# A change to a kernel

A Trainium2 kernel in raw Bass. Each change is traced through the code before it is run; then its result is given, and at the end why.

## The inputs

From the reference program:

~~~python
kernel_name = 'mk_conv_preact_d1_conv_nhwc384_839e98'
_drawn_inputs = setup_inputs
def setup_inputs(seed: int = 0):
    np.random.seed(seed)
    _w = jnp.asarray
    def _rec_inputs():
        import jax
        import jax.numpy as jnp
        _gk = jax.random.key(seed)
        x = -0.000357 + 1 * jax.random.normal(jax.random.fold_in(_gk, 1), (16, 56, 56, 384), jnp.float32)
        return x
    x = _rec_inputs()
    def _L0_conv_setup():
        import jax, jax.numpy as jnp
        import numpy as np
        WS = 7
        HEADS = 12
        HEAD_DIM = 32
        EMBED = 384
        SHIFTED = True
        DISP = WS // 2
        N = WS * WS
        NEG = float('-inf')
        def _shift_masks():
            ul = np.zeros((N, N), np.float32)
            ul[-DISP * WS:, :-DISP * WS] = NEG
            ul[:-DISP * WS, -DISP * WS:] = NEG
            lr = np.zeros((WS, WS, WS, WS), np.float32)
            lr[:, -DISP:, :, :-DISP] = NEG
            lr[:, :-DISP, :, -DISP:] = NEG
            lr = lr.reshape(N, N)
            return (ul, lr)
        def _rel_indices():
            idx = np.array([[x, y] for x in range(WS) for y in range(WS)])
            rel = idx[None, :, :] - idx[:, None, :] + WS - 1
            return rel
        key = jax.random.key(seed)
        k1, k2, k3, k4, k5 = jax.random.split(key, 5)
        B, H, W = (16, 56, 56)
        x = jax.random.normal(k1, (B, H, W, EMBED), jnp.float32)
        w_qkv = jax.random.normal(k2, (3 * HEADS * HEAD_DIM, EMBED), jnp.float32) * 0.02
        pos_emb = jax.random.normal(k3, (2 * WS - 1, 2 * WS - 1), jnp.float32)
        w_out = jax.random.normal(k4, (EMBED, HEADS * HEAD_DIM), jnp.float32) * 0.02
        b_out = jax.random.normal(k5, (EMBED,), jnp.float32) * 0.02
        return {'x': x, 'w_qkv': w_qkv, 'pos_emb': pos_emb, 'w_out': w_out, 'b_out': b_out}
    _L0_conv_all = _L0_conv_setup()
    _L0_conv_in = {k: v for k, v in _L0_conv_all.items() if k in ('w_qkv', 'pos_emb', 'w_out', 'b_out', )}
    del _L0_conv_all
    return {
        "x": x,
        "L0_conv_w_qkv": _L0_conv_in["w_qkv"],
        "L0_conv_pos_emb": _L0_conv_in["pos_emb"],
        "L0_conv_w_out": _L0_conv_in["w_out"],
        "L0_conv_b_out": _L0_conv_in["b_out"],
    }
def setup_inputs(seed=0):
    import zlib
    import numpy as np
    out = dict(_drawn_inputs(seed))
    spreads = {}
    factors = {'L0_conv_b_out': 2.851}
    for name, (base, spread) in spreads.items():
        noise = np.random.default_rng([zlib.crc32(name.encode()), seed]).standard_normal(out[name].shape)
        drawn = base * np.exp(spread * noise) if base else spread * noise
        out[name] = jnp.asarray(drawn.astype(out[name].dtype))
    for name, factor in factors.items():
        out[name] = (out[name] * factor).astype(out[name].dtype)
    return out
~~~

## The kernel

This version passes the check below. Parts that the changes do not touch are left out, as marked.

~~~python
from contextlib import ExitStack
from dataclasses import dataclass
import numpy as np
import concourse.bass as bass
from concourse import mybir
B, H, W, C = 16, 56, 56, 384
WS, HEADS, HD = 7, 12, 32
DISP = WS // 2
N = WS * WS
NW = W // WS
ROWS = B * (H // WS)
PAIRS = NW // 2
PT = 2 * N
RT = NW * N
HH = HEADS // 2
PAD = 64
KC = C // 128
GROUPS = 32
GC = C // GROUPS
EPS = 1e-5
TALL = WS - DISP
BIG = 1e30
SP_, SLABS, ST = 112, 4, 7
# ... lines 24 to 30 stand in the diff
for _name, _n in CONSTS:
    CONST_AT[_name] = (_at, _at + _n)
    _at += _n
CONST_COLS = _at
BIAS_ROWS, MASK_ROWS, MAX_ROWS = (0, 64), (49, 50, 51, 125, 126), (52, 113)
def place(kind, r, wc):
    if kind == 0:
        return r * 2 * WS + wc
    return wc * TALL + r if r < TALL else 2 * WS * TALL + wc * DISP + (r - TALL)
def constants():
# ... lines 41 to 56 stand in the diff
        t["flip"][N - 1 - tok, w * PAD + tok] = 1
        t["eye"][w * PAD + tok, tok] = 1
        t["window"][w * PAD:(w + 1) * PAD, w] = 1
    for at in BIAS_ROWS:
        t["picks"][tok, at + N - 1 - tok] = 1
    for row, pattern in zip(MASK_ROWS, (np.ones(N), right, ~right, low, ~low)):
        t["patterns"][:N, row] = BIG * pattern
    t["own_head"][:] = 1
    for at in MAX_ROWS:
# ... lines 66 to 90 left out
def need(eng, sem, value):
    if isinstance(value, int) and value <= 0:
        return
    eng.wait_ge(sem, value)
# ... lines 95 to 103 left out
LEAD = 4
BN_SPREAD, BN_EARLY = [7, 3, 1, 5, 7, 3, 1, 5], [11, 8, 5, 8, 0, 0, 0, 0]
PARTS = IMG_ROWS // 2
STAT_PART = PARTS - 2
@dataclass(frozen=True)
class Tick:
    image: object
    part: int
    @property
    def n(self):
        return self.image * PARTS + self.part
    @property
    def known(self):
        return isinstance(self.image, int)
    @property
    def first(self):
        return self.known and self.n == 0
    @property
    def last(self):
        return self.known and self.n == LAST
    @property
    def measures(self):
        return not (self.known and self.image == B - 1)
    @property
    def finishes(self):
        return self.part == STAT_PART and self.measures
    @property
    def back(self):
        return Tick(self.image, self.part - 1) if self.part else Tick(self.image - 1, PARTS - 1)
# ... lines 133 to 138 stand in the diff
def units_in(tk, ks=range(8)):
    return [u for k in ks for part in step_units(tk, k) for u in part]
PRO_UNITS = 12 + 2 + 2 + 3 + 13
IMAGE_UNITS = sum(len(units_in(Tick(0, part))) for part in range(PARTS))
# ... lines 143 to 156 left out
def build(nc, x, w_qkv, pos, w_out, b_out, const, y):
    fp32, f16, bf16, i32 = mybir.dt.float32, mybir.dt.float16, mybir.dt.bfloat16, mybir.dt.int32
    ALU, ACT, AX = mybir.AluOpType, mybir.ActivationFunctionType, mybir.AxisListType
# ... lines 160 to 162 left out
    with ctx:
        def sb(name, shape, dt):
            return ctx.enter_context(nc.sbuf_tensor(name, shape, dt))
        def sem(name):
            return ctx.enter_context(nc.semaphore(name))
        cst = sb("cst", [128, CONST_COLS], fp32)
        def const_of(name, rows=128):
            a, b = CONST_AT[name]
# ... lines 171 to 187 stand in the diff
        sg = sb("sg", [128, 3], fp32)
        sc = sb("sc", [128, 8], fp32)
# ... lines 190 to 211 left out
        rs2 = sb("rs2", [128, GROUPS], fp32)
        spread = sb("spread", [128, KC, GROUPS], fp32)
# ... lines 214 to 220 stand in the diff
        qk = sb("qk", [128, 4, KC, RT], f16)
        stack = sb("stack", [96, 2, 4, 2, KC, RT], f16)
        vh = sb("vh", [128, 2, PAIRS, HEADS, HD + 1], f16)
        vl = sb("vl", [128, 2, PAIRS, HEADS, HD], f16)
# ... lines 225 to 228 left out
        pf = sb("pf", [128, HEADS, N], fp32)
        ph = sb("ph", [128, HEADS, 2 * PAD], f16)
# ... lines 231 to 238 stand in the diff
        ps_post = ctx.enter_context(nc.psum_tensor("ps_post", [128, 512], fp32))
        ps_pj = [ctx.enter_context(nc.psum_tensor(f"ps_pj{i}", [128, 512], fp32)) for i in range(2)]
        rows_out = ps_sa[:, :, HH * N:(HH + 1) * N]
        pv_out = ps_pv[:, 0:HEADS * (HD + 1)].rearrange("p (h d) -> p h d", h=HEADS)
        at_out = ps_post[:, 0:KC * 128].rearrange("p (c n) -> p c n", c=KC)
# ... lines 244 to 251 left out
        s_bn = sem("slab_measured")
        s_fz = sem("statistics_step")
# ... lines 254 to 260 stand in the diff
        s_xh = sem("x_high_written")
        s_xl = sem("x_low_written")
        s_xb = sem("residual_made")
# ... lines 264 to 274 left out
        s_pl = [sem("probabilities_low_first"), sem("probabilities_low_second")]
        s_pv = sem("attended_in_psum")
        s_rv = sem("sums_inverted")
        s_av = sem("attended_normalized")
# ... lines 279 to 290 stand in the diff
            before = 10 + 20 * tk.n + 10 * (k // 4)
            return before + [u for u in ROW_UNITS if u[0] != "x"].index((kind, i))
        def x_units(tk, k, c):
            return 6 + 6 * tk.n + 3 * (k // 4) + c
        def x_free(tk, odd):
# ... lines 296 to 305 stand in the diff
                c0 = 2 * WS * pair + DISP
                pieces.append((0, split, dram[bass.ds(row_a, na), c0:c0 + 2 * WS, :]))
                pieces.append((split, PT, dram[bass.ds(row_b, nb), c0:c0 + 2 * WS, :]))
            else:
                c0, k = 2 * WS * pair + DISP, 2 * WS - DISP
                pieces.append((0, k * na, dram[bass.ds(row_a, na), c0:W, :].rearrange("r c f -> c r f")))
                pieces.append((k * na, split, dram[bass.ds(row_a, na), 0:DISP, :].rearrange("r c f -> c r f")))
# ... lines 313 to 323 stand in the diff
            return tk.image, first + DISP, after
        def ahead(tk):
            return Tick(tk.ahead_image, (tk.part + 1) % PARTS)
        def bias_kind(tk, odd, pair):
# ... lines 328 to 331 left out
        def _(sp):
            sp.dma_start(cst[:, :], const[:, :]).then_inc(s_const, 16)
            sp.dma_start(wnat[:, :, :], w_qkv.rearrange("(a p) c -> p a c", p=128)).then_inc(s_const, 16)
            sp.dma_start(wonat[:, :, :], w_out.rearrange("(a p) c -> p a c", p=128)).then_inc(s_const, 16)
            sp.dma_start(brow[:, :], b_out.rearrange("(a c) -> a c", a=1)).then_inc(s_const, 16)
            def slab(img, s, b):
                sp.dma_start(sx[:, b, :, :], xt[img, :, s * ST:(s + 1) * ST, :]).then_inc(s_slab[b], 16)
            slab(0, 0, 0)
            slab(0, 1, 1)
            sp.wait_ge(s_init, 1)
            row = 2 * WS - 1
            for r in range(WS):
                windows = bass.AP(pos.tensor, r * row, [[1, WS], [row, WS], [1, WS]])
                for at in (0, 64):
                    q = at + r * WS
                    sp.dma_start(bn[q:q + WS, :].rearrange("p (r c) -> p r c", r=WS), windows).then_inc(s_const, 16)
# ... lines 348 to 354 stand in the diff
                sp.wait_ge(s_bn, s - 1)
                slab(0, s, s % 2)
            sp.wait_ge(s_bn, SLABS - 1)
            slab(1, 0, 0)
            sp.wait_ge(s_bn, SLABS)
            slab(1, 1, 1)
            def reach(sem, value):
                if not (isinstance(value, int) and value <= 0):
                    sp.wait_ge(sem, value)
                    sp.sem_inc(s_reached, 1)
            def stack_row(b, done_units, free):
                reach(s_pjr, done_units)
                reach(s_st, free)
                for part, (kp, qp) in enumerate(((K_HIGH, Q_HIGH), (K_HIGH, Q_LOW), (K_LOW, Q_HIGH))):
                    to = slice(32 * part, 32 * part + 32)
                    for g in range(4):
                        sp.dma_start(stack[to, b, g, :, :, :],
                                     qk[32 * g:32 * g + 32, kp:qp + 1:qp - kp, :, :]).then_inc(s_stack[b], 16)
            stack_row(0, ROW_FIRST + ROW_UNITS.index(("k", KC - 1)) + 1, 0)
            def reload(tk, j):
# ... lines 375 to 385 stand in the diff
                n = tk.n
                for k in range(8):
                    odd, p, t = k // 4, k % 4, 8 * n + k
                    if k == 5 and tk.measures:
                        reach(s_bn, SLABS + 1 + n)
# ... lines 391 to 417 stand in the diff
            nc.gpsimd.memset(xh[:, :, :, :, :], 0.0).then_inc(s_init, 1)
            nc.gpsimd.memset(xl[:, :, :, :, :], 0.0).then_inc(s_init, 1)
# ... lines 420 to 423 left out
            for w in range(2):
                nc.gpsimd.memset(ph[:, :, w * PAD + N:(w + 1) * PAD], 1.0).then_inc(s_init, 1)
            pool.wait_ge(s_pre, 3)
            nc.gpsimd.partition_all_reduce(gmax[:, :], amax[:, :], 128, RMAX).then_inc(s_gmax, 1)
            def x_low(unit, index, slot, b, c, used):
                pool.wait_ge(s_pjr, unit)
                pool.wait_ge(s_xh, index + 1)
# ... lines 431 to 449 stand in the diff
                need(pool, s_pv, t)
                nc.gpsimd.tensor_tensor(pl[PAD:, :, PAD:PAD + N], pf[PAD:, :, :], ph[PAD:, :, PAD:PAD + N],
                                        ALU.subtract).then_inc(s_pl[1], 1)
# ... lines 453 to 456 left out
            def step(tk):
                n = tk.n
                for k in range(8):
# ... lines 460 to 462 left out
                    nc.gpsimd.tensor_tensor(
                        rb[:, :, :, :], tq[:, :, :].unsqueeze(2).broadcast_to([128, 2, HH, N]),
                        const_of("own_head").unsqueeze(1).unsqueeze(3).broadcast_to([128, 2, HH, N]),
                        ALU.mult).then_inc(s_rb, 1)
                    if not (tk.first and k < 1):
                        split_probabilities(t - 1, t + 1)
# ... lines 469 to 482 stand in the diff
                act.wait_ge(s_pj, unit)
                if kind == "v":
                    need(act, s_pv, p_free)
                    nc.scalar.activation(vh[:, b, i, :, 0:HD], ps_pj[bank][:, 0:C].rearrange("p (h d) -> p h d", h=HEADS),
                                         ACT.Copy).then_inc(s_hi, 1)
                else:
                    need(act, stack_sem, stack_need)
                    nc.scalar.activation(qk[:, K_HIGH if kind == "k" else Q_HIGH, i, :], ps_pj[bank][:, 0:RT],
                                         ACT.Copy).then_inc(s_hi, 1)
            def x_high(unit, slot, b, c, used):
                act.wait_ge(s_pjr, unit)
                need(act, s_pj, used)
                nc.scalar.activation(xh[:, b, c, :, 0:N], xn[:, slot, :, :], ACT.Copy).then_inc(s_xh, 1)
# ... lines 496 to 513 left out
            def x_highs(tk, k):
                for at, kind, c in x_before(tk, k):
                    odd = at // 4
                    x_high(unit_count(tk, at, kind, c), c, odd, c, x_free(tk, odd))
            def step(tk):
                for k in range(8):
# ... lines 520 to 525 stand in the diff
                        units(tk, k, 0)
                    shift_rows(t)
                    if not (tk.first and k < 1):
                        probabilities_high(t - 1)
                    if not (tk.last and k >= 4):
                        x_highs(tk, k)
# ... lines 532 to 540 stand in the diff
                nc.scalar.activation(tq[:, :, :], rows_out, ACT.Copy).then_inc(s_tc, 1)
            def probabilities(t):
# ... lines 543 to 556 left out
            def image(m):
                for part in range(PARTS):
                    step(Tick(m, part))
            for m in range(B):
                image(m)
            end = 8 * (LAST + 1)
            probabilities(end - 1)
            attended_high(end - 3)
# ... lines 565 to 570 stand in the diff
            def pre(ins):
                made[0] += 1
                ins.then_inc(s_pre, 1)
                dve.wait_ge(s_pre, made[0])
            def measure(slab_slot, groups, done, b=0):
                for g in groups:
                    last = nc.vector.bn_stats(st6[:, slab_slot, g, :], sx[:, b, :, g * GC:(g + 1) * GC])
                if done:
                    last.then_inc(s_bn, 1)
# ... lines 580 to 582 left out
            dve.wait_ge(s_const, 16 * (4 + 2 * WS))
            nc.vector.tensor_reduce(amax[:, 0:1], wnat[:, :, :], AX.XY, ALU.max, apply_absolute_value=True).then_inc(s_pre, 1)
# ... lines 585 to 602 left out
            pre(nc.vector.tensor_copy(bt[:, :, :].rearrange("p a b -> p (a b)"), const_of("mask_rows")))
            for w in range(2):
                cols = slice(w * PAD, w * PAD + N)
                for part, at in ((bhi, 0), (blo, 64)):
                    nc.vector.tensor_copy(bt[at:at + N, :, cols],
                                          part[at:at + N, :].unsqueeze(1).broadcast_to([N, 4, N])).then_inc(s_bias, 1)
            for hh in range(2):
                nc.vector.scalar_tensor_tensor(mt[:, hh, :], const_of("picks"), p2[:, 2:3], const_of("patterns"),
                                               ALU.mult, ALU.add).then_inc(s_bias, 1)
            nc.vector.tensor_copy(eb[:, :], const_of("eye")).then_inc(s_bias, 1)
# ... lines 613 to 615 left out
            for kind in ("w", "o"):
                for c in range(KC):
                    for a in range(3 if kind == "w" else 1):
# ... lines 619 to 621 left out
                        dve.wait_ge(s_pj, u + 1)
                        nc.vector.tensor_scalar(hi_[:, c, cols], ps_pj[u % 2][:, 0:C], s, None, ALU.mult).then_inc(s_cast, 1)
                        dve.wait_ge(s_cast, u + 1)
                        nc.vector.scalar_tensor_tensor(lo_[:, c, cols], ps_pj[u % 2][:, 0:C], s, hi_[:, c, cols],
                                                       ALU.mult, ALU.subtract).then_inc(s_pjr, 1)
                        u += 1
            dve.wait_ge(s_pj, u + 1)
            nc.vector.tensor_tensor(bc[:, :, :], mask_c, ps_pj[u % 2][:, 0:N].unsqueeze(1).broadcast_to([128, 4, N]),
# ... lines 630 to 636 stand in the diff
                                        ALU.add).then_inc(s_fz, 1)
                nc.vector.tensor_reduce(red2[:, :], st6[:, :, :, 2:6:3].rearrange("p s g e -> p g s e"), AX.XY,
                                        ALU.add).then_inc(s_fz, 1)
            def stat_mean(unit, bank):
                dve.wait_ge(s_pj, unit)
                nc.vector.tensor_copy(meanb[:, :], ps_pj[bank][:, 0:GROUPS]).then_inc(s_pjr, 1)
            def stat_after_mean(slot, base, i):
                dve.wait_ge(s_fz, base + 2 + i)
                if i == 0:
                    ins = nc.vector.tensor_tensor(dev[:, :, :, :], st6[:, :, :, 1:5:3].rearrange("p s g e -> p s e g"),
                                                  meanb[0:SP_, :].unsqueeze(1).unsqueeze(1).broadcast_to(
                                                      [SP_, SLABS, 2, GROUPS]), ALU.subtract)
                elif i == 1:
                    ins = nc.vector.tensor_tensor(dev2[:, :, :, :], dev[:, :, :, :], dev[:, :, :, :], ALU.mult)
                elif i == 2:
                    ins = nc.vector.tensor_reduce(red3[:, :], dev2[:, :, :, :].rearrange("p s e g -> p g (s e)"), AX.X,
                                                  ALU.add)
                elif i == 3:
                    ins = nc.vector.scalar_tensor_tensor(red4[:, :], red2[:, :], 2.0 / (ST * GC), red3[:, :], ALU.mult,
                                                         ALU.add)
                elif i == 4:
                    ins = nc.vector.tensor_tensor(spread[:, :, :], group, meanb[:, :].unsqueeze(1).broadcast_to(
                        [128, KC, GROUPS]), ALU.mult)
                else:
                    ins = nc.vector.tensor_reduce(coef[:, slot, 0:KC], spread[:, :, :], AX.X, ALU.add)
                ins.then_inc(s_fz, 1)
            def stat_var(unit, bank):
                dve.wait_ge(s_pj, unit)
                nc.vector.tensor_scalar(varb[:, :], ps_pj[bank][:, 0:GROUPS], EPS, None, ALU.add).then_inc(s_pjr, 1)
                dve.wait_ge(s_pjr, unit)
                nc.vector.tensor_scalar(rs1[:, :].bitcast(i32), varb[:, :].bitcast(i32), 1, None,
                                        ALU.logical_shift_right).then_inc(s_fz, 1)
            def stat_root(slot, base, i):
                v, y = varb[:, :], rs0[:, :]
                dve.wait_ge(s_fz, base + FZ_SPREAD + 1 + i)
                if i == 0:
                    ins = nc.vector.tensor_scalar(y.bitcast(i32), rs1[:, :].bitcast(i32), -1.0, float(0x5F3759DF),
                                                  ALU.mult, ALU.add)
                elif i < 10 and i % 3 == 1:
                    ins = nc.vector.scalar_tensor_tensor(rs1[:, :], y, -0.5, v, ALU.mult, ALU.mult)
                elif i < 10 and i % 3 == 2:
                    ins = nc.vector.tensor_tensor(rs2[:, :], rs1[:, :], y, ALU.mult)
                elif i < 10:
                    ins = nc.vector.scalar_tensor_tensor(y, rs2[:, :], 1.5, y, ALU.add, ALU.mult)
                elif i == 10:
                    ins = nc.vector.tensor_tensor(spread2[:, :, :], group, y.unsqueeze(1).broadcast_to(
                        [128, KC, GROUPS]), ALU.mult)
                else:
                    ins = nc.vector.tensor_reduce(coef[:, slot, KC:2 * KC], spread2[:, :, :], AX.X, ALU.add)
                ins.then_inc(s_fz, 1)
# ... lines 687 to 692 left out
            dve.wait_ge(s_pjr, u + 1)
# ... lines 694 to 702 left out
            def x_norm(unit, bank, index, slot, img, c):
                dve.wait_ge(s_pj, unit)
                need(dve, s_xh, index - KC + 1)
                need(dve, s_xl, index - KC + 1)
                nc.vector.tensor_scalar(xn[:, slot, :, :].rearrange("p w n -> p (w n)"), ps_pj[bank][:, 0:RT],
                                        coef[:, img, c:c + 1], coef[:, img, KC + c:KC + c + 1],
                                        ALU.subtract, ALU.mult).then_inc(s_pjr, 1)
            def low(bank, hi, kind, i, b, p_free, stack_sem, stack_need):
                dve.wait_ge(s_hi, hi)
                if kind == "v":
                    need(dve, s_pv, p_free)
                    nc.vector.tensor_tensor(vl[:, b, i, :, :], ps_pj[bank][:, 0:C].rearrange("p (h d) -> p h d", h=HEADS),
                                            vh[:, b, i, :, 0:HD], ALU.subtract).then_inc(s_pjr, 1)
                else:
                    need(dve, stack_sem, stack_need)
                    hp, lp = (K_HIGH, K_LOW) if kind == "k" else (Q_HIGH, Q_LOW)
                    nc.vector.tensor_tensor(qk[:, lp, i, :], ps_pj[bank][:, 0:RT], qk[:, hp, i, :],
                                            ALU.subtract).then_inc(s_pjr, 1)
# ... lines 721 to 747 left out
            def logits(t, tk, k):
                dve.wait_ge(s_sa, t + 1)
                bias = bc[:, bias_kind(tk, k // 4, k % 4), :]
                nc.vector.tensor_tensor(lg[:, :, :, :], ps_sa[:, :, 0:HH * N].rearrange("p a (h n) -> p a h n", h=HH),
# ... lines 752 to 760 stand in the diff
                                        ALU.max).then_inc(s_mx, 1)
            def maxima_by_window(t, k):
                dve.wait_ge(s_mx, t + 1)
                nc.vector.tensor_tensor(
                    mw[:, :, :, :], mx[:, k % 2, :].rearrange("p (a h) -> p a h", a=2).unsqueeze(2).broadcast_to([128, 2, 2, HH]),
                    const_of("window").unsqueeze(1).unsqueeze(3).broadcast_to([128, 2, 2, HH]), ALU.mult).then_inc(s_mw, 1)
            def max_columns(part):
                at = MAX_ROWS[part]
# ... lines 769 to 773 left out
            def maxima_low(t):
                dve.wait_ge(s_mh, t + 1)
                nc.vector.tensor_tensor(max_columns(1), mw[:, :, :, :], max_columns(0), ALU.subtract).then_inc(s_ml, 1)
# ... lines 777 to 779 left out
            def normalize(t):
                dve.wait_ge(s_rv, t + 1)
# ... lines 782 to 791 stand in the diff
                need(dve, s_pv, t)
                nc.vector.tensor_tensor(pl[0:PAD, :, 0:N], pf[0:PAD, :, :], ph[0:PAD, :, 0:N],
                                        ALU.subtract).then_inc(s_pl[0], 1)
            def step(tk):
# ... lines 796 to 798 left out
                def between(since=4):
# ... lines 800 to 802 left out
                    if f:
                        if f is stat_after_mean and i == 0:
                            dve.wait_ge(s_pjr, unit_count(tk, 4, "mean", 0))
                        f(tk.image + 1, FZ * (tk.image + 1), i)
                for k in range(8):
# ... lines 808 to 830 left out
                    if tk.measures and groups_at[k]:
                        measure((tk.part + 1) % PARTS, range(measured, measured + groups_at[k]),
# ... lines 833 to 840 stand in the diff
                    if not (tk.last and k >= 4):
                        units(tk, k, 2)
                    between()
                    between()
            def image(m):
                for part in range(PARTS):
                    step(Tick(m, part))
            for m in range(B):
                image(m)
            end = 8 * (LAST + 1)
# ... lines 851 to 864 stand in the diff
            def bank_free(unit):
                need(pe, s_pjr, unit - 2)
            pe.wait_ge(s_const, 16 * (4 + 2 * WS))
            u = 0
            for kind in ("w", "o"):
                for c in range(KC):
                    for a in range(3 if kind == "w" else 1):
# ... lines 872 to 875 left out
                        m.then_inc(s_pj, 1)
                        u += 1
            bank_free(u + 1)
            pe.wait_ge(s_pre, BS_MADE)
# ... lines 880 to 886 stand in the diff
                pe.wait_ge(s_fz, fz)
                mm(ps_pj[bank][:, 0:GROUPS], const_of("mean_of", SP_), (red1 if kind == "mean" else red4)[:, :],
                   start=True, stop=True).then_inc(s_pj, 1)
# ... lines 890 to 892 left out
            def x_unit(unit, bank, b, c, loaded):
                bank_free(unit)
                pe.wait_ge(s_load[b], loaded)
# ... lines 896 to 898 left out
                m.then_inc(s_pj, 1)
            def project_unit(unit, bank, kind, i, b, x_ready):
# ... lines 901 to 913 left out
                m.then_inc(s_pj, 1)
# ... lines 915 to 970 left out
            def attend(t, tk, k):
                odd, p = k // 4, k % 4
                for w in range(2):
                    pe.wait_ge(s_pl[w], t + 1)
                pe.wait_ge(s_pjr, v_unit(tk, odd, p) + 1)
                need(pe, s_av, t)
                for h in range(HEADS):
                    out, v = pv_out[:, h, :], vh[:, odd, p, h, :]
                    mm(out, ph[:, h, :], v, start=True, stop=False, skip_group_check=True)
# ... lines 980 to 999 stand in the diff
            def step(tk):
                for k in range(8):
                    t = 8 * tk.n + k
                    if not (tk.first and k < 1):
# ... lines 1004 to 1010 stand in the diff
                        attend(t - 2, *back(tk, k, 2))
# ... lines 1012 to 1019 stand in the diff
                for part in range(PARTS):
                    step(Tick(m, part))
            pe.wait_ge(s_init, 8)
            pe.wait_ge(s_zero, 1)
            pe.wait_ge(s_bias, 7)
            for m in range(B):
# ... lines 1026 to 1039 stand in the diff
    arrays = {"x": x, "w_qkv": L0_conv_w_qkv, "pos": L0_conv_pos_emb, "w_out": L0_conv_w_out,
              "b_out": L0_conv_b_out, "tables": constants()}
    arrays = {f"in_{k}": np.ascontiguousarray(v) for k, v in arrays.items()}
# ... lines 1043 to 1048 left out
~~~

## The check

Each version is built for the chip and then run in the instruction-level simulator with its race detector on. The run must end, and the outputs must be finite and agree with the reference within bounds. A version can fail by a data race, a semaphore race, a deadlock, NaN or inf, wrong values, a read of memory that it has not written, or a refusal by the build. The simulator fills memory that was never written with NaN and refuses most reads of bytes that still belong to an earlier tile.

## Change 1, to the kernel above

~~~diff
--- before.py
+++ after.py
@@ -24,7 +24,7 @@
 HALVES = 2 * SLABS
 IMG_ROWS = H // WS
 LAST = ROWS // 2 - 1
-CONSTS = [("ident", 128), ("perm_in", 2 * PT), ("perm_out", 256), ("flip", 128), ("mask_rows", 512),
+CONSTS = [("ident", 128), ("perm_in", 2 * PT), ("perm_out", 128), ("flip", 128), ("mask_rows", 512),
           ("picks", 128), ("patterns", 128), ("mask", 4 * N), ("eye", N), ("window", 2), ("own_head", HH),
           ("group", KC * GROUPS), ("mean_of", 128), ("ones", 128)]
 CONST_AT, _at = {}, 0
@@ -41,16 +41,16 @@
     t = {n: np.zeros((128, k), np.float32) for n, k in CONSTS}
     t["ident"][:] = np.eye(128)
     pin = t["perm_in"].reshape(128, 2, PT)
-    pout = t["perm_out"].reshape(128, 2, 128)
+    pout = t["perm_out"]
     for kind in range(2):
         for r in range(WS):
             for wc in range(2 * WS):
                 w, c = divmod(wc, WS)
                 pin[place(kind, r, wc), kind, w * N + r * WS + c] = 1
-                pout[w * PAD + r * WS + c, kind, place(kind, r, wc)] = 1
-        pads = [w * PAD + i for w in range(2) for i in range(N, PAD)]
-        for n, p in enumerate(pads):
-            pout[p, kind, PT + n] = 1
+                pout[w * PAD + r * WS + c, place(0, r, wc)] = 1
+    pads = [w * PAD + i for w in range(2) for i in range(N, PAD)]
+    for n, p in enumerate(pads):
+        pout[p, PT + n] = 1
     tok = np.arange(N)
     low, right = tok // WS >= TALL, tok % WS >= TALL
     for w in range(2):
@@ -133,6 +133,34 @@
     @property
     def ahead_image(self):
         return self.image + (self.part + 1) // PARTS
+CHUNKS, OVER, SHARE = RT // 128, RT % 128, 128 // (RT % 128)
+IN_IMAGE = H // WS
+XB, XB_AHEAD, BIAS_AHEAD = 8, 6, 2
+STEPS = PAIRS * ROWS + 6
+def chunk_at(t):
+    row, p = divmod(t, PAIRS)
+    row, part = {2: (row - 1, 0), 3: (row - 1, 1), 0: (row - 2, 2), 1: (row - 2, CHUNKS)}[p]
+    if not 0 <= row < ROWS or part == CHUNKS and row % SHARE != SHARE - 1:
+        return None
+    return row, part
+CHUNK_STEPS = [t for t in range(STEPS) if chunk_at(t)]
+CHUNK_INDEX = {chunk_at(t): o for o, t in enumerate(CHUNK_STEPS)}
+def chunks_before(t):
+    return sum(u < t for u in CHUNK_STEPS)
+def pieces(row, part):
+    if part == CHUNKS:
+        half = OVER * IN_IMAGE
+        return [(half * i, half * i + half, row // IN_IMAGE + i + 1 - SHARE // IN_IMAGE, None) for i in range(SHARE // IN_IMAGE)]
+    image, r = divmod(row, IN_IMAGE)
+    out, top, a, b = [], (WS * r + DISP) * W, part * 128, part * 128 + 128
+    cut = H * W - top
+    if a < cut:
+        out.append((0, min(b, cut) - a, image, top + a))
+    if b > cut:
+        out.append((max(a, cut) - a, 128, image, max(a, cut) - cut))
+    return out
+def moved(o):
+    return 16 * sum(len(pieces(*chunk_at(CHUNK_STEPS[i]))) for i in range(o % XB, o + 1, XB))
 def step_units(tk, k):
     first, second, third = ([u for u in part if u[0] != "x" or not tk.last] for part in FILL[k % 4])
     return first, second, [("mean", 0)] * (k == 4 and tk.finishes) + [("var", 0)] * (k == 5 and tk.finishes) + third
@@ -171,17 +199,23 @@
             return cst[0:rows, a:b]
         ident = const_of("ident")
         perm_in = const_of("perm_in", PT).rearrange("p (k n) -> p k n", k=2)
-        perm_out = const_of("perm_out").rearrange("p (k n) -> p k n", k=2)
+        perm_out = const_of("perm_out")
         mask_c = const_of("mask").rearrange("p (k n) -> p k n", k=4)
         group = const_of("group").rearrange("p (c g) -> p c g", c=KC)
-        wnat = sb("wnat", [128, 9, C], fp32)
+        with nc.sbuf_tensor("wnat", [128, 9, C], fp32) as wnat:
+            pass
+        ath = sb("ath", [128, 2, KC, RT], f16)
+        atl = sb("atl", [128, 2, KC, RT], f16)
+        overh = sb("overh", [128, KC, 128], f16)
+        overl = sb("overl", [128, KC, 128], f16)
+        bout = sb("bout", [128, C], fp32)
+        sb("unused", [128, 9 * C - 2 * KC * RT - KC * 128 - C], fp32)
         wonat = sb("wonat", [128, 3, C], fp32)
         wh = sb("wh", [128, KC, 3 * C], f16)
         wl = sb("wl", [128, KC, 3 * C], f16)
         woh = sb("woh", [128, KC, C], f16)
         wol = sb("wol", [128, KC, C], f16)
         brow = sb("brow", [1, C], fp32)
-        bout = sb("bout", [PT, C], fp32)
         amax = sb("amax", [128, 3], fp32)
         gmax = sb("gmax", [128, 3], fp32)
         p2 = sb("p2", [128, 3], fp32)
@@ -214,7 +248,7 @@
         spread2 = sb("spread2", [128, KC, GROUPS], fp32)
         coef = sb("coef", [128, B + 2, 2 * KC], fp32)
         xs = sb("xs", [PT, 2, PAIRS, C], fp32)
-        xb = sb("xb", [PT, 8, C], fp32)
+        xb = sb("xb", [128, XB, C], fp32)
         xn = sb("xn", [128, KC, NW, N], fp32)
         xh = sb("xh", [128, 2, KC, NW, PAD], f16)
         xl = sb("xl", [128, 2, KC, NW, PAD], f16)
@@ -231,8 +265,6 @@
         pl = sb("pl", [128, HEADS, 2 * PAD], f16)
         rv = sb("rv", [128, HEADS], fp32)
         av = sb("av", [128, HEADS, HD], fp32)
-        ath = sb("ath", [128, KC, PT], f16)
-        atl = sb("atl", [128, KC, PT], f16)
         ps_sa = ctx.enter_context(nc.psum_tensor("ps_sa", [128, 2, 512], fp32))
         ps_st = ctx.enter_context(nc.psum_tensor("ps_st", [128, 2, 512], fp32))
         ps_pv = ctx.enter_context(nc.psum_tensor("ps_pv", [128, 512], fp32))
@@ -254,7 +286,8 @@
         s_reached = sem("sp_waits_met")
         s_load = [sem("row_loaded_even"), sem("row_loaded_odd")]
         s_stack = [sem("stacks_filled_even"), sem("stacks_filled_odd")]
-        s_store = [sem(f"pair_stored_{i}") for i in range(8)]
+        s_dense = [sem(f"chunk_loaded_{i}") for i in range(XB)]
+        s_store = [sem(f"chunk_stored_{i}") for i in range(XB)]
         s_pj = sem("unit_in_psum")
         s_pjr = sem("unit_taken")
         s_hi = sem("high_part_written")
@@ -279,12 +312,12 @@
         s_at = sem("attended_transposed")
         s_ah = sem("attended_high")
         s_al = sem("attended_low")
+        s_over = sem("rest_of_row_kept")
         s_out = sem("output_in_psum")
         s_fin = sem("output_made")
         K_LOW, K_HIGH, Q_HIGH, Q_LOW = range(4)
         STACK = 12 * 16
         LOADS = (2 * 3 + 4) * 16
-        STORES = [32, 32, 32, 64]
         def unit_count(tk, k, kind, i):
             return units_before(tk) + unit_at(tk, k, kind, i) + 1
         def hi_index(tk, k, kind, i):
@@ -296,10 +329,10 @@
             if tk.first and not odd:
                 return ROW_FIRST + ROW_UNITS.index(("v", PAIRS - 1)) + 1
             return unit_count(tk if odd else tk.back, 3 if odd else 7, "v", PAIRS - 1)
-        def move_row(eng, dram_, tile_of, sems, pair, load, at):
+        def load_pair(eng, tile_of, sems, pair, at):
             na, nb = TALL, DISP
             image, row_a, row_b = at
-            dram = dram_[image]
+            dram = x[image]
             split = 2 * WS * na
             pieces = []
             if pair < PAIRS - 1:
@@ -313,11 +346,26 @@
                 pieces.append((split, split + k * nb, dram[bass.ds(row_b, nb), c0:W, :].rearrange("r c f -> c r f")))
                 pieces.append((split + k * nb, PT, dram[bass.ds(row_b, nb), 0:DISP, :].rearrange("r c f -> c r f")))
             for a, b, d in pieces:
-                t = tile_of[a:b]
-                if load:
-                    eng.dma_start(t, d).then_inc(sems, 16)
-                else:
-                    eng.dma_start(d, t).then_inc(sems, 16)
+                eng.dma_start(tile_of[a:b], d).then_inc(sems, 16)
+        x_flat, y_flat = (a.rearrange("b h w c -> b (h w) c") for a in (x, y))
+        def chunk_of(dram, image, token, n):
+            if token is None:
+                top = (WS * IN_IMAGE + DISP - 1) % H
+                return dram[image, top:H:WS, W - OVER:W, :]
+            return (x_flat if dram is x else y_flat)[image, token:token + n, :]
+        def attended_parts(at, row, p):
+            to = at[:, row % 2, :, :].rearrange("p c (r w) -> p c r w", w=W)
+            from_ = at_out[:, :, 0:PT].rearrange("p c (r w) -> p c r w", w=2 * WS)
+            first = 2 * WS * p + DISP
+            n = min(2 * WS, W - first)
+            parts = [(to[:, :, :, first:first + n], from_[:, :, :, 0:n])]
+            if n < 2 * WS:
+                parts.append((to[:, :, :, 0:2 * WS - n], from_[:, :, :, n:2 * WS]))
+            return parts
+        def over_columns(row):
+            image, r = divmod(row, IN_IMAGE)
+            at = OVER * (IN_IMAGE * (image % (SHARE // IN_IMAGE)) + (r + 1) % IN_IMAGE)
+            return slice(at, at + OVER)
         def rows_of(tk, odd):
             first = 2 * WS * tk.part + WS * odd
             after = 2 * WS * ((tk.part + 1) % PARTS) if odd else first + WS
@@ -348,7 +396,7 @@
             def load_row(tk, odd):
                 at = rows_of(tk, odd)
                 for p in range(PAIRS):
-                    move_row(sp, x, xs[:, odd, p, :], s_load[odd], p, True, at)
+                    load_pair(sp, xs[:, odd, p, :], s_load[odd], p, at)
             load_row(Tick(0, 0), 0)
             load_row(Tick(0, 0), 1)
             for s in range(2, SLABS):
@@ -375,11 +423,10 @@
                 odd, p = j // 4, j % 4
                 if tk.last:
                     return
-                reach(s_xb, 8 * tk.n + j + 1)
                 if p == 0:
                     reach(s_pj, ROW_FIRST + 13 if tk.first and odd else
                           (ROW_FIRST if tk.first else unit_count(tk.back, 4 * odd + X_TICK[2], "x", 2)))
-                move_row(sp, x, xs[:, odd, p, :], s_load[odd], p, True, rows_of(ahead(tk), odd))
+                load_pair(sp, xs[:, odd, p, :], s_load[odd], p, rows_of(ahead(tk), odd))
             for j in range(LEAD):
                 reload(Tick(0, 0), j)
             def step(tk):
@@ -391,27 +438,37 @@
                         slab_at = ((tk.part + 2) % PARTS) * ST
                         img = (tk.image + (tk.part + 2) // PARTS + 1) & (B - 1)
                         sp.dma_start(sx[:, n % 2, :, :], xt[img, :, slab_at:slab_at + ST, :]).then_inc(s_slab[n % 2], 16)
-                    if not (tk.first and k < 3):
-                        store(t - 3, tk, k - 3)
+                    store(t)
+                    load_chunk(t + XB_AHEAD)
                     if p == 1 and not (tk.last and odd):
                         stack_row(1 - odd, unit_count(tk, 4 * odd + 1, "k", 2), 8 * n + 4 * odd)
                     if not (tk.last and k + LEAD >= 8):
                         reload(tk if k + LEAD < 8 else ahead(tk), (k + LEAD) % 8)
-            def store(t, tk, j):
-                reach(s_fin, t + 1)
-                if j < 0:
-                    tk, j = tk.back, j + 8
-                at = rows_of(tk, j // 4)
-                move_row(sp, y, xb[:, j, :], s_store[j], j % 4, False, at)
+            def load_chunk(t):
+                if not chunk_at(t):
+                    return
+                o = chunks_before(t)
+                if o >= XB:
+                    reach(s_store[o % XB], moved(o - XB))
+                for a, b, image, token in pieces(*chunk_at(t)):
+                    sp.dma_start(xb[a:b, o % XB, :], chunk_of(x, image, token, b - a)).then_inc(s_dense[o % XB], 16)
+            def store(t):
+                if not chunk_at(t):
+                    return
+                o = chunks_before(t)
+                reach(s_fin, o + 1)
+                for a, b, image, token in pieces(*chunk_at(t)):
+                    sp.dma_start(chunk_of(y, image, token, b - a), xb[a:b, o % XB, :]).then_inc(s_store[o % XB], 16)
             def image(m):
                 for part in range(PARTS):
                     step(Tick(m, part))
             for m in range(B):
                 image(m)
-            for j in range(5, 8):
-                store(8 * LAST + j, Tick(B - 1, PARTS - 1), j)
-            for j in range(8):
-                sp.wait_ge(s_store[j], STORES[j % 4] * (LAST + 1))
+            for t in range(8 * (LAST + 1), STEPS):
+                store(t)
+                load_chunk(t + XB_AHEAD)
+            for o in range(len(CHUNK_STEPS) - XB, len(CHUNK_STEPS)):
+                sp.wait_ge(s_store[o % XB], moved(o))
         @block.gpsimd
         def _(pool):
             nc.gpsimd.memset(bn[:, :], 0.0).then_inc(s_init, 1)
@@ -431,19 +488,17 @@
                 need(pool, s_pj, used)
                 nc.gpsimd.tensor_tensor(xl[:, b, c, :, 0:N], xn[:, slot, :, :], xh[:, b, c, :, 0:N],
                                         ALU.subtract).then_inc(s_xl, 1)
-            def residual(t, n, j):
-                if j >= 8:
-                    n, j = n + 1, j - 8
-                pool.wait_ge(s_load[j // 4], LOADS * (n + 1))
-                need(pool, s_store[j], STORES[j % 4] * n)
-                nc.gpsimd.tensor_tensor(xb[:, j, :], xs[:, j // 4, j % 4, :], bout[:, :], ALU.add).then_inc(s_xb, 1)
+            def residual(t):
+                if not chunk_at(t):
+                    return
+                o = chunks_before(t)
+                pool.wait_ge(s_dense[o % XB], moved(o))
+                nc.gpsimd.tensor_tensor(xb[:, o % XB, :], xb[:, o % XB, :], bout[:, :], ALU.add).then_inc(s_xb, 1)
             for c in range(KC):
                 x_low(ROW_FIRST - KC + c + 1, c, c, 0, c, 0)
             for c in range(KC):
                 x_low(ROW_FIRST + ROW_UNITS.index(("x", c)) + 1, KC + c, c, 1, c, 0)
             pool.wait_ge(s_pjr, 14)
-            for j in range(LEAD):
-                residual(j, 0, j)
             def split_probabilities(t, spread):
                 pool.wait_ge(s_rb, spread)
                 pool.wait_ge(s_ph, t + 1)
@@ -469,14 +524,16 @@
                         pool.wait_ge(s_pl[1], t)
                     if not (tk.last and k >= 4):
                         x_lows(tk, k)
-                    if not (tk.last and k + LEAD >= 8):
-                        residual(t + LEAD, n, k + LEAD)
+                    residual(t + BIAS_AHEAD)
             def image(m):
                 for part in range(PARTS):
                     step(Tick(m, part))
             for m in range(B):
                 image(m)
             split_probabilities(8 * (LAST + 1) - 1, 8 * (LAST + 1))
+            pool.wait_ge(s_pl[1], 8 * (LAST + 1))
+            for t in range(8 * (LAST + 1), STEPS):
+                residual(t + BIAS_AHEAD)
         @block.scalar
         def _(act):
             def high(unit, kind, i, b, p_free, stack_sem, stack_need, bank):
@@ -520,6 +577,8 @@
                     t = 8 * tk.n + k
                     if not (tk.first and k < 1):
                         probabilities(t - 1)
+                    if k % 4 == 3 and t > 3:
+                        keep_over(t - 4)
                     if not (tk.first and k < 3):
                         attended_high(t - 3)
                     if not (tk.last and k >= 4):
@@ -532,9 +591,21 @@
                         units(tk, k, 1)
                         units(tk, k, 2)
             def attended_high(t):
+                row, p = divmod(t, PAIRS)
                 act.wait_ge(s_at, t + 1)
-                need(act, s_out, t)
-                nc.scalar.activation(ath[:, :, :], at_out[:, :, 0:PT], ACT.Copy).then_inc(s_ah, 1)
+                if row >= 2:
+                    act.wait_ge(s_out, CHUNK_INDEX[row - 2, CHUNKS - 1] + 1)
+                for to, from_ in attended_parts(ath, row, p):
+                    ins = nc.scalar.activation(to, from_, ACT.Copy)
+                ins.then_inc(s_ah, 1)
+            def keep_over(t):
+                row = t // PAIRS
+                act.wait_ge(s_al, t + 1)
+                if row >= SHARE:
+                    act.wait_ge(s_out, CHUNK_INDEX[row // SHARE * SHARE - 1, CHUNKS] + 1)
+                for over, of in ((overh, ath), (overl, atl)):
+                    ins = nc.scalar.activation(over[:, :, over_columns(row)], of[:, row % 2, :, RT - OVER:RT], ACT.Copy)
+                ins.then_inc(s_over, 1)
             def shift_rows(t):
                 act.wait_ge(s_tp, t + 1)
                 need(act, s_rb, t)
@@ -565,6 +636,7 @@
             probabilities_high(end - 1)
             attended_high(end - 2)
             attended_high(end - 1)
+            keep_over(end - 1)
         @block.vector
         def _(dve):
             made = [0]
@@ -630,7 +702,7 @@
                                     ALU.add).then_inc(s_pjr, 1)
             u += 1
             dve.wait_ge(s_pj, u + 1)
-            nc.vector.tensor_copy(bout[:, :], ps_pj[u % 2][0:PT, 0:C]).then_inc(s_pjr, 1)
+            nc.vector.tensor_copy(bout[:, :], ps_pj[u % 2][:, 0:C]).then_inc(s_pjr, 1)
             u += 1
             def stat_sums():
                 nc.vector.tensor_reduce(red1[:, :], st6[:, :, :, 1:5:3].rearrange("p s g e -> p g s e"), AX.XY,
@@ -752,9 +824,14 @@
                                         bias.unsqueeze(1).unsqueeze(1).broadcast_to([128, 2, HH, N]),
                                         ALU.add).then_inc(s_lg, 1)
             def attended_low(t):
+                row, p = divmod(t, PAIRS)
                 dve.wait_ge(s_ah, t + 1)
-                need(dve, s_out, t)
-                nc.vector.tensor_tensor(atl[:, :, :], at_out[:, :, 0:PT], ath[:, :, :], ALU.subtract).then_inc(s_al, 1)
+                if row >= 2:
+                    dve.wait_ge(s_out, CHUNK_INDEX[row - 2, CHUNKS - 1] + 1)
+                    dve.wait_ge(s_over, row - 1)
+                for (to, from_), (high, _) in zip(attended_parts(atl, row, p), attended_parts(ath, row, p)):
+                    ins = nc.vector.tensor_tensor(to, from_, high, ALU.subtract)
+                ins.then_inc(s_al, 1)
             def maxima(t, k):
                 dve.wait_ge(s_lg, t + 1)
                 nc.vector.tensor_reduce(mx[:, k % 2, :], lg[:, :, :, :].rearrange("p a h n -> p (a h) n"), AX.X,
@@ -782,10 +859,13 @@
                 need(dve, s_at, t)
                 nc.vector.tensor_tensor(av[:, :, :], pv_out[:, :, 0:HD], rv[:, :].unsqueeze(2).broadcast_to([128, HEADS, HD]),
                                         ALU.mult).then_inc(s_av, 1)
-            def output(t, j):
-                dve.wait_ge(s_out, t + 1)
-                dve.wait_ge(s_xb, t + 1)
-                nc.vector.scalar_tensor_tensor(xb[:, j % 8, :], ps_post[0:PT, 0:C], sc[0:PT, 2:3], xb[:, j % 8, :],
+            def output(t):
+                if not chunk_at(t):
+                    return
+                o = chunks_before(t)
+                dve.wait_ge(s_out, o + 1)
+                dve.wait_ge(s_xb, o + 1)
+                nc.vector.scalar_tensor_tensor(xb[:, o % XB, :], ps_post[:, 0:C], sc[:, 2:3], xb[:, o % XB, :],
                                                ALU.mult, ALU.add).then_inc(s_fin, 1)
             def split_probabilities(t):
                 dve.wait_ge(s_ph, t + 1)
@@ -833,8 +913,7 @@
                                 measured + groups_at[k] == GROUPS, (n + 1) % 2)
                         measured += groups_at[k]
                     between(5)
-                    if not (tk.first and k < 3):
-                        output(t - 3, k - 3)
+                    output(t)
                     between(5)
                     if not (tk.first and k < 1):
                         split_probabilities(t - 1)
@@ -851,14 +930,15 @@
             attended_low(end - 3)
             invert(end - 2)
             normalize(end - 2)
-            output(end - 3, 5)
+            output(end)
             split_probabilities(end - 1)
             attended_low(end - 2)
             invert(end - 1)
             normalize(end - 1)
-            output(end - 2, 6)
+            output(end + 1)
             attended_low(end - 1)
-            output(end - 1, 7)
+            for t in range(end + 2, STEPS):
+                output(t)
         @block.tensor
         def _(pe):
             mm = nc.tensor.matmul
@@ -880,7 +960,7 @@
             mm(ps_pj[u % 2][:, 0:N], const_of("flip", N), bs[0:N, :], start=True, stop=True).then_inc(s_pj, 1)
             u += 1
             bank_free(u + 1)
-            mm(ps_pj[u % 2][0:PT, 0:C], const_of("ones", 1)[:, 0:PT], brow[:, :], start=True, stop=True).then_inc(s_pj, 1)
+            mm(ps_pj[u % 2][:, 0:C], const_of("ones", 1), brow[:, :], start=True, stop=True).then_inc(s_pj, 1)
             u += 1
             def stat_unit(kind, unit, bank, fz):
                 bank_free(unit)
@@ -980,20 +1060,28 @@
                     mm(out[:, 0:HD], ph[:, h, :], vl[:, odd, p, h, :], start=False, stop=False, skip_group_check=True)
                     m = mm(out, pl[:, h, :], v, start=False, stop=True, skip_group_check=True)
                 m.then_inc(s_pv, 1)
-            def transpose_attended(t, k):
+            def transpose_attended(t):
                 pe.wait_ge(s_av, t + 1)
-                need(pe, s_fin, t)
+                need(pe, s_fin, chunks_before(t + 3))
                 for c in range(KC):
                     m = nc.tensor.transpose(at_out[:, c, :],
-                                            av[:, 4 * c:4 * c + 4, :].rearrange("p h d -> p (h d)"),
-                                            perm_out[:, 1 if k % 4 == PAIRS - 1 else 0, :])
+                                            av[:, 4 * c:4 * c + 4, :].rearrange("p h d -> p (h d)"), perm_out)
                 m.then_inc(s_at, 1)
             def project_out(t):
-                pe.wait_ge(s_al, t + 1)
+                if not chunk_at(t):
+                    return
+                row, part = chunk_at(t)
+                pe.wait_ge(s_al, min(t - 2, PAIRS * ROWS))
+                need(pe, s_fin, chunks_before(t))
+                if part == CHUNKS:
+                    pe.wait_ge(s_over, row + 1)
                 for c in range(KC):
-                    for n_, (a, w) in enumerate(((ath, woh), (ath, wol), (atl, woh))):
-                        m = mm(ps_post[0:PT, 0:C], a[:, c, :], w[:, c, :], start=c == 0 and n_ == 0,
-                               stop=c == KC - 1 and n_ == 2)
+                    if part == CHUNKS:
+                        high, low = overh[:, c, :], overl[:, c, :]
+                    else:
+                        high, low = (a[:, row % 2, c, part * 128:part * 128 + 128] for a in (ath, atl))
+                    for n_, (a, w) in enumerate(((high, woh), (high, wol), (low, woh))):
+                        m = mm(ps_post[:, 0:C], a, w[:, c, :], start=c == 0 and n_ == 0, stop=c == KC - 1 and n_ == 2)
                 m.then_inc(s_out, 1)
             def back(tk, k, lag):
                 return (tk, k - lag) if k >= lag else (tk.back, k - lag + 8)
@@ -1004,7 +1092,7 @@
                         transposed_scores(t - 1, *back(tk, k, 1))
                     scores(t, tk, k)
                     if not (tk.first and k < 3):
-                        transpose_attended(t - 3, k - 3 + 8)
+                        transpose_attended(t - 3)
                     if not (tk.last and k >= 4):
                         units(tk, k, 0)
                     if not (tk.first and k < 2):
@@ -1012,8 +1100,7 @@
                     shift_rows(t)
                     if not (tk.last and k >= 4):
                         units(tk, k, 1)
-                    if not (tk.first and k < 3):
-                        project_out(t - 3)
+                    project_out(t)
                     if not (tk.last and k >= 4):
                         units(tk, k, 2)
             def image(m):
@@ -1026,14 +1113,15 @@
                 image(m)
             end = 8 * (LAST + 1)
             transposed_scores(end - 1, Tick(B - 1, PARTS - 1), 7)
-            transpose_attended(end - 3, 5)
+            transpose_attended(end - 3)
             attend(end - 2, Tick(B - 1, PARTS - 1), 6)
-            project_out(end - 3)
-            transpose_attended(end - 2, 6)
+            project_out(end)
+            transpose_attended(end - 2)
             attend(end - 1, Tick(B - 1, PARTS - 1), 7)
-            project_out(end - 2)
-            transpose_attended(end - 1, 7)
-            project_out(end - 1)
+            project_out(end + 1)
+            transpose_attended(end - 1)
+            for t in range(end + 2, STEPS):
+                project_out(t)
 def kernel(x, L0_conv_w_qkv, L0_conv_pos_emb, L0_conv_w_out, L0_conv_b_out):
     import concourse.bacc as bacc
     from concourse.bass_utils import run_bass_kernel_spmd
~~~

### Trace

1. The diff, hunk by hunk.
 - Constants: `perm_out` shrinks to one 128-column permutation with `place(0, ...)`.
 - Module helpers: `chunk_at`, `CHUNK_STEPS`, `CHUNK_INDEX`, `chunks_before`, `pieces`, `moved`.
 - SBUF: `wnat` is released and its bytes hold `ath`, `atl`, `overh`, `overl`, `bout`, `unused`; `xb` becomes [128, 8, C].
 - Semaphores: `s_dense` (8) and `s_over` are new; `s_store` counts chunks.
 - SP: `load_pair`, `load_chunk`, `store`; `reach(s_xb, ...)` leaves `reload`.
 - Pool: `residual` works in place on `xb`.
 - ACT: `attended_high` in parts, plus `keep_over`.
 - DVE: `bout` on 128 partitions, `attended_low` in parts, `output(t)` per chunk.
 - PE: a 128-row bias unit, one permutation, `project_out(t)` per chunk, new waits and tails.

2. Schedule numbers. RT = 392, CHUNKS = 3, OVER = 8, SHARE = 16, IN_IMAGE = 8, ROWS = 128, STEPS = 518. Row r has part 0 at step 4r+6, part 1 at 4r+7, part 2 at 4r+8, and the over chunk at 4r+9 only when r % 16 == 15. Steps below 6 return None. Row 0 gives 6, 7, 8 and nothing at 9; row 15 gives 66 to 69; row 127 gives 514 to 517. Step 513 (row 126) is None. The tuple `(0, 0)` is truthy, so index 0 is kept.

3. Does every output token get stored once, in the right place? For r = 7, top = 52·56 = 2912 and cut = 224. Part 0 is one piece; part 1 is (0, 96, token 3040) and (96, 128, token 0); part 2 is (0, 128, token 32). The over chunk uses `top` = 58 % 56 = 2, so image rows 2, 9, ..., 51 and columns 48 to 55. Window row r ends at image row (7r+9) % 56, which is entry (r+1) % 8, exactly `over_columns`. Row 15 gives images 0 and 1 on partitions 0-63 and 64-127, matching `image % 2`. Per image 8·384 + 64 = 3136 tokens. This closes.

4. Column order in `ath`. `at_out` is ordered r·14+wc for every pair, since `pout` uses `place(0, ...)`. Pair 3 has first = 45, n = 11: columns 45-55 come from 0:11 and 0-2 from 11:14. Pairs 0-2 fill 3-44. All 392 columns are written before row r is projected. The 30 pad rows map to columns 98-127, so the transpose stays a full permutation.

5. Aliasing. `wnat` holds 9·384·4 = 13824 bytes. The replacements hold 4704+4704+768+768+1536+1344 = 13824. Total SBUF falls, because the old `bout`, `ath` and `atl` are gone. Could `bout` be written while PE still reads `wnat`? The copy follows `dve.wait_ge(s_pj, u + 1)` on the fourteenth unit, after the nine units that transpose `wnat`. The DVE maximum over `wnat` is earlier on the same engine, with a `s_pre` increment. ACT's first `ath` write waits on `s_at`, which follows `s_av` and all of that. Pool reads `bout` after `s_pjr` 14. The handle is used after its context exits; the kernel shows no check against that, and the remaining risk is in the builder.

6. The `xb` ring. `load_chunk(t + 6)` on SP waits `reach(s_store[o % XB], moved(o - XB))`. Eight chunks span at least 9 steps, so chunk o-8 was stored at step t-3 or before: no wait on a later store. Chunk order is load, `s_dense`, Pool add, `s_xb`, DVE, `s_fin`, store, `s_store`. Is a count reachable by mixed DMAs? The next load of a slot is issued only after the previous load and store are complete, so only one chunk's pieces are in flight per semaphore. The Trainium skill's DMA page warns that two DMAs sharing a semaphore may mix; here the wait is always for their full sum. Pool's `residual(t + 2)` needs SP step t-4, so no cycle forms. Pool's tail reaches 514-517; SP has loaded 517 at step 511.

7. The removed `reach(s_xb, ...)` in `reload`. Pool no longer reads `xs`. The remaining reader is PE's x unit; the `p == 0` wait on `s_pj` for x unit 2 covers all units of that row, and later pairs follow it on SP.

8. `ps_post`. `project_out(t)` waits `s_al` ≥ min(t-2, 512) and `s_fin` ≥ chunks_before(t); thus `at_out` of pair t-3 is fully read. `transpose_attended(t')` waits for all outputs of steps below t'+3. What about a step without a chunk, say 9? PE skips `project_out(9)`, so nothing waits on `s_al` 7 before `transpose_attended(7)` overwrites `at_out`. It waits `s_av` ≥ 8, from `normalize(7)`. In the printed tail `attended_low(end - 3)` comes before `normalize(end - 2)` on DVE, and `attended_low` itself waited on `s_ah`. The loop's own order of these two is in left-out lines. The skill calls the VectorE queue strict FIFO and says the next op does not start until the pipe is empty; `measure`, which signals only on its last `bn_stats`, leans on the same order. The suspicion closes through that wait if the loop matches the tail.

9. Row double buffer. `attended_high` of row r+2 runs at step 4r+11 and waits for the chunk at 4r+8. `attended_low` also waits `s_over` ≥ r+1, given by `keep_over` at ACT step 4r+7. ACT's rewrite of columns 48-55 is at pair 3 of row r+2, after `s_at` through a `normalize` issued behind that DVE wait. `keep_over` waits `s_al` ≥ 4r+4, so both high and low are complete. Row 16's `keep_over` (step 71) waits for the over chunk of row 15 (step 69). Over chunk r waits `s_over` ≥ r+1. The last `keep_over(end - 1)` brings `s_over` to 128, which step 517 needs.

10. Tail order. PE: transpose(509), attend(510), out(512), transpose(510), attend(511), skip 513, transpose(511), out(514..517). DVE: low(509), normalize(510), output(512), split(511), low(510), normalize(511), skip, low(511), output(514..517). transpose(510) needs output(512), which needs out(512), issued earlier. out(514) needs `s_al` 512, given by low(511). SP's last waits use `moved(o)` of the last eight chunks. No cycle.

11. Operands. The parts are [128, 3, 7, n], three free dimensions, as `mw` already uses on `tensor_tensor`. The lhsT slices are 128 contiguous f16 columns; the output is 384 fp32 in one bank. ACT and DVE read PSUM, and Pool touches only SBUF. A 3-D DRAM view against a 2-D tile was already the form of `move_row`. `ones` gives [1, 128] and `brow` [1, 384]. `sc[:, 2:3]` now needs partitions 98-127; its write is left out, though `sc` has 128 rows and the weight-scaling ops work on 128 partitions.

12. Weighing. No certain fault was met. The riskiest new access is the transpose into `at_out` after a step without a chunk, closed by `pe.wait_ge(s_av, t + 1)` together with DVE order. Lesser risks are the released `wnat` handle and the unprinted write of `sc`. The forecast is a pass.

Verdict before the run: it passes the check (chance of passing: 84 in 100).

### Result

The version passed the check. It also gave the right result on a Trainium2 chip.

## Why change 1 passed

A near version failed with a data race:

~~~text
RaceCondition: Serialization hazard (Pool instruction with Q7 core 0 reading SBUF partitions 64-79 then Pool instruction with Q7 core 4 reading SBUF partitions 64-79): the earlier instruction is Pool instruction #1811 and engine Pool is only synchronized with Pool instructions through #1810 when the current instruction issues; two Q7 cores both reading, or both writing, the same 16 SBUF partitions at the same time can corrupt data and hang the Pool engine (seen on trn2 hardware). Make the Pool engine wait for the earlier instruction's completion before it issues the current one.
Earlier instruction:
[cut]
~~~

From that version to this one:

~~~diff
--- before.py
+++ after.py
@@ -532,4 +532,5 @@
                 image(m)
             split_probabilities(8 * (LAST + 1) - 1, 8 * (LAST + 1))
+            pool.wait_ge(s_pl[1], 8 * (LAST + 1))
             for t in range(8 * (LAST + 1), STEPS):
                 residual(t + BIAS_AHEAD)
~~~

The easiest place to break was Pool's tail. The last `split_probabilities` there ends with a subtraction on operands such as `pl[PAD:, :, PAD:PAD + N]`, which start at partition 64. The new tail then runs `residual`, whose operand `xb[:, o % XB, :]` starts at partition 0.

Q7 cores are counted from an operand's start partition (a settled fact). Core 0 therefore serves partitions 64-79 in the subtraction and core 4 serves them in the residual. `pool.wait_ge(s_pl[1], 8 * (LAST + 1))` makes Pool wait for the 512th increment, so the subtraction has completed first. The residual's own `s_dense` wait concerns a DMA and does not cover this.

The near version lacks exactly that line. Its message names core 0 and then core 4 on partitions 64-79, with Pool synchronized one instruction short. The instruction texts are cut, so the pair is likely the final split and the first tail `residual`. Inside the loop, `pool.wait_ge(s_pl[1], t)` plays the same part.

The rule that two cores must not read the same 16 partitions at once comes from the message. The GPSIMD page of the Trainium skill states that consecutive Pool instructions are no barrier between cores.

The trace in hindsight. The forecast was right, but no step reached the Pool tail hazard. Step 6 followed `residual` only through SP and semaphore counts, and step 12 ranked the `at_out` transpose as riskiest.

The recounts hold: 13824 bytes, cut 224, steps 514 to 517, a least span of 9 steps, and 3136 tokens per image.

Step 8 quotes the skill only in part, and as a general rule it is false, in "the next op does not start until the pipe is empty": the skill's VectorE page says this but adds that an op that is not held starts earlier, and that the DRAIN is no data-visibility fence. Its loop order also rested on left-out lines.

The run settles the doubts about the released `wnat` handle and the write of `sc`.

To carry over. When a change adds a Pool instruction next to one whose operands start at another partition, map the Q7 cores of both from their start partitions. Then find the Pool wait on the earlier one's completion, in the tail as well as in the loop.
